# A change to a kernel

A Trainium2 kernel in Tile for eight cores. Each change is traced through the code before it is run; then its result is given, and at the end why.

## The reference

~~~python
import numpy as np
import jax
import jax.numpy as jnp
def _softmax(x, axis=-1):
    return jax.nn.softmax(x, axis=axis)
def _gelu(x):
    return jax.nn.gelu(x, approximate=True)
def _silu(x):
    return jax.nn.silu(x)
def _sigmoid(x):
    return jax.nn.sigmoid(x)
def _layernorm(x, axis=-1, eps=1e-05):
    m = jnp.mean(x, axis=axis, keepdims=True)
    v = jnp.var(x, axis=axis, keepdims=True)
    return (x - m) / jnp.sqrt(v + eps)
def _scatter_add(tgt, idx, src, axis=0):
    return tgt.at[idx].add(src)
def _segment_sum(src, seg, n):
    return jax.ops.segment_sum(src, seg, n)
kernel_name = 'mk_seq_preln_d1_jaxref_r8_db6601'
def setup_float32(seed: int=0):
    np.random.seed(seed)
    _w = jnp.asarray
    def _L0_attn_setup():
        import math
        import jax, jax.numpy as jnp
        import numpy as np
        D_MODEL = 512
        N_HEADS = 32
        N_KV_HEADS = 8
        D_HEAD = D_MODEL // N_HEADS
        GROUP = N_HEADS // N_KV_HEADS
        ROPE = dict(rope_theta=500000.0, factor=32.0, hi_freq_factor=4.0, lo_freq_factor=1.0, original_context_length=1024)
        def _rope_cos_sin(head_dim, pos, dtype):
            idx = jnp.arange(0, head_dim, 2, dtype=jnp.float32) / head_dim
            freq = 1.0 / (2.0 * math.pi) * ROPE['rope_theta'] ** (-idx)
            factor, lo, hi = (ROPE['factor'], ROPE['lo_freq_factor'], ROPE['hi_freq_factor'])
            L0 = ROPE['original_context_length']
            freq_low, freq_high = (lo / L0, hi / L0)
            freq_scaled = jnp.where(freq < freq_low, freq / factor, freq)
            smooth = jnp.clip((L0 * freq - lo) / (hi - lo), 0.0, 1.0)
            freq_smooth = (1.0 - smooth) * (freq / factor) + smooth * freq
            is_mid = (freq >= freq_low) & (freq <= freq_high)
            freq = jnp.where(is_mid, freq_smooth, freq_scaled)
            phase = 2.0 * math.pi * pos.astype(jnp.float32)[:, None] * freq[None, :]
            emb = jnp.concatenate([phase, phase], axis=-1)
            return (jnp.cos(emb).astype(dtype), jnp.sin(emb).astype(dtype))
        def _rotate_half(x):
            h = x.shape[-1] // 2
            return jnp.concatenate([-x[..., h:], x[..., :h]], axis=-1)
        key = jax.random.key(0)
        ks = jax.random.split(key, 5)
        B, T = (1, 256)
        s = 0.02
        return {'resid': jax.random.normal(ks[0], (B, T, D_MODEL), jnp.float32), 'Wq': jax.random.normal(ks[1], (D_MODEL, D_MODEL), jnp.float32) * s, 'Wk': jax.random.normal(ks[2], (D_MODEL, N_KV_HEADS * D_HEAD), jnp.float32) * s, 'Wv': jax.random.normal(ks[3], (D_MODEL, N_KV_HEADS * D_HEAD), jnp.float32) * s, 'Wo': jax.random.normal(ks[4], (D_MODEL, D_MODEL), jnp.float32) * s}
    _L0_attn_in = _L0_attn_setup()
    def _L0_ffn_setup():
        import jax, jax.numpy as jnp
        import numpy as np
        D = 512
        F = 1376
        B, S = (4, 256)
        key = jax.random.key(0)
        k_x, k_g, k_u, k_d = jax.random.split(key, 4)
        scale = 0.02
        return {'x': jax.random.normal(k_x, (B, S, D), dtype=jnp.float32), 'W_gate': jax.random.normal(k_g, (F, D), dtype=jnp.float32) * scale, 'W_up': jax.random.normal(k_u, (F, D), dtype=jnp.float32) * scale, 'W_down': jax.random.normal(k_d, (D, F), dtype=jnp.float32) * scale}
    _L0_ffn_in = _L0_ffn_setup()
    _d = {'L0_attn_resid': _L0_attn_in['resid'], 'L0_attn_Wq': _L0_attn_in['Wq'], 'L0_attn_Wk': _L0_attn_in['Wk'], 'L0_attn_Wv': _L0_attn_in['Wv'], 'L0_attn_Wo': _L0_attn_in['Wo'], 'L0_ffn_W_gate': _L0_ffn_in['W_gate'], 'L0_ffn_W_up': _L0_ffn_in['W_up'], 'L0_ffn_W_down': _L0_ffn_in['W_down']}
    _x0 = _d['L0_attn_resid']
    _d['L0_attn_resid'] = jax.random.normal(jax.random.fold_in(jax.random.key(0), 1), (4, 512, 512), dtype=_x0.dtype)
    del _x0
    return _d
def reference_float32(L0_attn_resid, L0_attn_Wq, L0_attn_Wk, L0_attn_Wv, L0_attn_Wo, L0_ffn_W_gate, L0_ffn_W_up, L0_ffn_W_down):
    def _L0_attn_ref(resid, Wq, Wk, Wv, Wo):
        import math
        import jax, jax.numpy as jnp
        import numpy as np
        D_MODEL = 512
        N_HEADS = 32
        N_KV_HEADS = 8
        D_HEAD = D_MODEL // N_HEADS
        GROUP = N_HEADS // N_KV_HEADS
        ROPE = dict(rope_theta=500000.0, factor=32.0, hi_freq_factor=4.0, lo_freq_factor=1.0, original_context_length=1024)
        def _rope_cos_sin(head_dim, pos, dtype):
            idx = jnp.arange(0, head_dim, 2, dtype=jnp.float32) / head_dim
            freq = 1.0 / (2.0 * math.pi) * ROPE['rope_theta'] ** (-idx)
            factor, lo, hi = (ROPE['factor'], ROPE['lo_freq_factor'], ROPE['hi_freq_factor'])
            L0 = ROPE['original_context_length']
            freq_low, freq_high = (lo / L0, hi / L0)
            freq_scaled = jnp.where(freq < freq_low, freq / factor, freq)
            smooth = jnp.clip((L0 * freq - lo) / (hi - lo), 0.0, 1.0)
            freq_smooth = (1.0 - smooth) * (freq / factor) + smooth * freq
            is_mid = (freq >= freq_low) & (freq <= freq_high)
            freq = jnp.where(is_mid, freq_smooth, freq_scaled)
            phase = 2.0 * math.pi * pos.astype(jnp.float32)[:, None] * freq[None, :]
            emb = jnp.concatenate([phase, phase], axis=-1)
            return (jnp.cos(emb).astype(dtype), jnp.sin(emb).astype(dtype))
        def _rotate_half(x):
            h = x.shape[-1] // 2
            return jnp.concatenate([-x[..., h:], x[..., :h]], axis=-1)
        B, T, _ = resid.shape
        q = (resid @ Wq).reshape(B, T, N_HEADS, D_HEAD).transpose(0, 2, 1, 3)
        k = (resid @ Wk).reshape(B, T, N_KV_HEADS, D_HEAD).transpose(0, 2, 1, 3)
        v = (resid @ Wv).reshape(B, T, N_KV_HEADS, D_HEAD).transpose(0, 2, 1, 3)
        cos, sin = _rope_cos_sin(D_HEAD, jnp.arange(T), resid.dtype)
        cos = cos[None, None]
        sin = sin[None, None]
        q = q * cos + _rotate_half(q) * sin
        k = k * cos + _rotate_half(k) * sin
        qg = q.reshape(B, N_KV_HEADS, GROUP, T, D_HEAD)
        att = jnp.einsum('bhgqd,bhkd->bhgqk', qg.astype(jnp.float32), k.astype(jnp.float32)) / math.sqrt(D_HEAD)
        causal = jnp.tril(jnp.ones((T, T), dtype=bool))
        att = jnp.where(causal[None, None, None], att, -jnp.inf)
        probs = jax.nn.softmax(att, axis=-1).astype(resid.dtype)
        ctx = jnp.einsum('bhgqk,bhkd->bhgqd', probs, v)
        out = ctx.reshape(B, N_HEADS, T, D_HEAD).transpose(0, 2, 1, 3).reshape(B, T, D_MODEL)
        return out @ Wo
    def _L0_ffn_ref(x, W_gate, W_up, W_down):
        import jax, jax.numpy as jnp
        import numpy as np
        D = 512
        F = 1376
        B, S = (4, 256)
        out_shape = x.shape[:-1] + (W_down.shape[0],)
        xt = x.reshape(-1, x.shape[-1])
        up = xt @ W_up.T
        gate = jax.nn.silu(xt @ W_gate.T)
        y = gate * up @ W_down.T
        return y.reshape(out_shape)
    x = L0_attn_resid
    x = x + _L0_attn_ref(_layernorm(x, axis=-1), L0_attn_Wq, L0_attn_Wk, L0_attn_Wv, L0_attn_Wo)
    x = x + _L0_ffn_ref(_layernorm(x, axis=-1), L0_ffn_W_gate, L0_ffn_W_up, L0_ffn_W_down)
    return x
_drawn_inputs = setup_float32
def setup_float32(seed=0):
    import zlib
    import numpy as np
    out = dict(_drawn_inputs(seed))
    spreads = {}
    factors = {'L0_attn_Wq': 8.0, 'L0_attn_Wk': 8.0}
    for name, (base, spread) in spreads.items():
        noise = np.random.default_rng([zlib.crc32(name.encode()), seed]).standard_normal(out[name].shape)
        drawn = base * np.exp(spread * noise) if base else spread * noise
        out[name] = jnp.asarray(drawn.astype(out[name].dtype))
    for name, factor in factors.items():
        out[name] = (out[name] * factor).astype(out[name].dtype)
    return out
def setup_inputs():
    return {k: jnp.asarray(v).astype(jnp.bfloat16) for k, v in setup_float32(0).items()}
def reference(**inputs):
    out = reference_float32(**{k: v.astype(jnp.float32) for k, v in inputs.items()})
    return jax.tree.map(lambda v: v.astype(jnp.bfloat16), out)
~~~

## The kernel

This version passes the check below.

~~~python
import math
import ml_dtypes
import numpy as np
import concourse.bass as bass
from concourse import mybir
ACT = mybir.ActivationFunctionType
ALU = mybir.AluOpType
AX = mybir.AxisListType
BF = mybir.dt.bfloat16
F32 = mybir.dt.float32
NEG = -1.0e30
GROUPS = [list(range(8))]
FT = [128] * 10 + [96]
T_COS, T_SIN, T_CQ, T_MN = 0, 256, 512, 768
T_W = 896
SAFE = 1.0e30
C_ID, C_S, C_RM, C_K1, C_COS, C_SIN = 0, 128, 640, 644, 645, 1157
C_A, C_W = 645, 1669
def input_shard_spec():
    every = ("core_a", "core_b", "hbm")
    return {
        "L0_attn_resid": (("core_a", "core_b"), None, None),
        "L0_ffn_W_gate": (every, None),
        "L0_ffn_W_up": (every, None),
        "L0_ffn_W_down": (every, None),
    }
def _rope_tables(pos):
    theta, factor, hi, lo, l0 = 500000.0, 32.0, 4.0, 1.0, 1024
    f32 = np.float32
    idx = np.arange(0, 16, 2, dtype=f32) / f32(16)
    freq = (f32(1.0 / (2.0 * math.pi)) * np.power(f32(theta), -idx)).astype(f32)
    scaled = np.where(freq < f32(lo / l0), freq / f32(factor), freq)
    smooth = np.clip((f32(l0) * freq - f32(lo)) / f32(hi - lo), 0.0, 1.0).astype(f32)
    fsm = (1.0 - smooth) * (freq / f32(factor)) + smooth * freq
    mid = (freq >= f32(lo / l0)) & (freq <= f32(hi / l0))
    freq = np.where(mid, fsm, scaled).astype(f32)
    phase = (f32(2.0 * math.pi) * pos.astype(f32)[:, None] * freq[None, :]).astype(f32)
    emb = np.concatenate([phase, phase], axis=-1)
    return np.cos(emb), np.sin(emb)
def _shift(pos):
    return np.where(pos == 0, 0.0, np.where(pos < 16, 15.0, np.where(pos < 64, 35.0, 50.0)))
def _tables():
    t = np.zeros((2, 128, T_W), np.float32)
    m = np.zeros((2, 128, 256), np.float32)
    for h in range(2):
        i = np.arange(256)
        pos = 128 * (i // 64) + 64 * h + i % 64
        cos, sin = _rope_tables(pos)
        t[h, :, T_COS : T_COS + 256] = np.tile(cos.T, (8, 1))
        t[h, :, T_SIN : T_SIN + 256] = np.tile(sin.T, (8, 1))
        t[h, 16::32, T_CQ : T_CQ + 256] = -4.0 * _shift(pos)
        p, q = np.arange(128)[:, None], np.arange(128)[None, :] % 64
        m[h] = np.where(np.arange(256)[None, :] <= pos[0:128, None], 0.0, NEG)
        t[h, :, T_MN : T_MN + 128] = np.where(p <= 64 * h + q, 3.0e38, 0.0)
    c = np.zeros((128, C_W), np.float32)
    c[:, C_ID : C_ID + 128] = np.eye(128)
    rot = np.zeros((128, 128), np.float32)
    for g in range(8):
        for d in range(8):
            rot[16 * g + d + 8, 16 * g + d] = -1.0
            rot[16 * g + d, 16 * g + d + 8] = 1.0
    for s in range(2):
        sel = np.zeros((128, 128), np.float32)
        for g in range(s, 8, 2):
            for d in range(16):
                sel[16 * g + d, 32 * (g // 2) + d] = 1.0
        c[:, C_S + 256 * s : C_S + 256 * s + 128] = sel
        c[:, C_S + 256 * s + 128 : C_S + 256 * s + 256] = rot @ sel
    for gi in range(4):
        c[32 * gi : 32 * gi + 32, C_RM + gi] = 1.0
    c[16::32, C_K1] = 1.0
    cos, sin = _rope_tables(np.arange(512))
    c[:, C_COS : C_COS + 512] = np.tile(cos.T, (8, 1))
    c[:, C_SIN : C_SIN + 512] = np.tile(sin.T, (8, 1))
    return tuple(a.astype(ml_dtypes.bfloat16) for a in (t, c, m))
def kernel(tc, ins, outs):
    nc = tc.nc
    x = ins["L0_attn_resid"]
    wq, wk, wv, wo = (ins["L0_attn_W" + n] for n in "qkvo")
    wg, wu, wd = (ins["L0_ffn_W_" + n] for n in ("gate", "up", "down"))
    out = outs[0]
    tab_np, con_np, msk_np = _tables()
    tab_d = nc.inline_tensor(tab_np, name="rope_and_masks")
    con_d = nc.inline_tensor(con_np, name="constants")
    msk_d = nc.inline_tensor(msk_np, name="causal_mask")
    with (
        tc.sbuf_pool(name="sb", bufs=1) as sb,
        tc.sbuf_pool(name="wk2", bufs=2) as w2,
        tc.sbuf_pool(name="wk4", bufs=4) as w4,
        tc.psum_pool(name="psc", bufs=1) as psc,
        tc.psum_pool(name="ps2", bufs=2) as ps2,
        tc.psum_pool(name="psm", bufs=3) as psm,
    ):
        xt = sb.tile([128, 4, 512], BF, name="xt")
        con = sb.tile([128, C_W], BF, name="con")
        wq_s = sb.tile([128, 4, 512], BF, name="wq_s")
        wk_s = sb.tile([128, 4, 128], BF, name="wk_s")
        wv_s = sb.tile([128, 4, 128], BF, name="wv_s")
        wo_s = sb.tile([128, 4, 512], BF, name="wo_s")
        wgn = sb.tile([128, 2, 2, 512], BF, name="wgn")
        wdn = sb.tile([64, 1376], BF, name="wdn")
        tab = sb.tile([128, T_W], BF, name="tab")
        xo = sb.tile([128, 2, 512], BF, name="xo")
        nhalf = sb.tile([128, 4], F32, name="nhalf")
        nc.gpsimd.memset(nhalf[:], -0.5)
        warm = sb.tile([128, 512], BF, name="warm")
        nc.vector.memset(warm[:], 0.0)
        nc.sync.dma_start(out=xt[:, 0, :], in_=x[0, 0:128, :])
        nc.scalar.dma_start(out=xt[:, 1, :], in_=x[0, 128:256, :])
        nc.sync.dma_start(out=wk_s[:], in_=wk.rearrange("(p k) n -> p k n", p=128))
        nc.sync.dma_start(out=con[:, 0:C_A], in_=con_d[:, 0:C_A])
        nc.scalar.dma_start(out=wq_s[:], in_=wq.rearrange("(p k) n -> p k n", p=128))
        nc.scalar.dma_start(out=con[:, C_A:], in_=con_d[:, C_A:])
        nc.sync.dma_start(out=xt[:, 2:4, :], in_=x[0, 256:512, :].rearrange("(j p) d -> p j d", p=128))
        nc.scalar.dma_start(out=wgn[:, 0, 0, :], in_=wg[0:128, :])
        nc.scalar.dma_start(out=wgn[0:44, 0, 1, :], in_=wg[128:172, :])
        h = nc.sync.snap(nc.sync.partition_id() % 2)
        nc.sync.dma_start(out=tab[:], in_=tab_d[bass.ds(h, 1)].rearrange("o p w -> (o p) w"))
        nc.sync.dma_start(out=wgn[:, 1, 0, :], in_=wu[0:128, :])
        nc.sync.dma_start(out=wgn[0:44, 1, 1, :], in_=wu[128:172, :])
        nc.sync.dma_start(out=wdn[:], in_=wd[:, :])
        nc.sync.dma_start(out=wv_s[:], in_=wv.rearrange("(p k) n -> p k n", p=128))
        for jj in range(2):
            nc.sync.dma_start(
                out=xo[64 * jj : 64 * jj + 64, :, :],
                in_=x.rearrange("o (t jj two p) d -> two jj p (o t) d", two=2, p=64, jj=2)[bass.ds(h, 1), jj].rearrange(
                    "o p t d -> (o p) t d"
                ),
            )
        nc.sync.dma_start(out=wo_s[:], in_=wo.rearrange("(k p) n -> p k n", p=128))
        msk = sb.tile([128, 256], BF, name="msk")
        nc.sync.dma_start(out=msk[:], in_=msk_d[bass.ds(h, 1)].rearrange("o p w -> (o p) w"))
        ident = con[:, C_ID : C_ID + 128]
        def warmup(n):
            pw = psc.tile([128, 512], F32, name="cx")
            for _ in range(n):
                nc.tensor.matmul(pw[:], lhsT=warm[:, 0:128], rhs=warm[:], start=True, stop=True)
        vaug = sb.tile([128, 4, 8, 17], BF, name="vaug")
        nc.gpsimd.memset(vaug[:], 1.0)
        mine = sb.tile([128, 2080], BF, name="mine")
        nc.gpsimd.memset(mine[96:128, 2016:2080], 0.0)
        wall = sb.tile([128, 8, 2080], BF, name="wall")
        left = sb.tile([128, 2, 4, 8, 44], BF, name="left")
        pd = []
        for i in range(3):
            t_ = sb.tile([128, 4, 256], BF, name=f"pd{i}")
            nc.vector.memset(t_[:, :, 0:64], 0.0)
            pd.append(t_)
        rmask = sb.tile([128, 5], F32, name="rmask")
        class Norm:
            def __init__(self, srcs, dsts):
                self.srcs, self.dsts, self.n = srcs, dsts, len(srcs)
                self.st = w4.tile([128, 2, 6], F32, name="st")
                self.mv = w4.tile([128, 2, 2], F32, name="mv")
                self.rs = w4.tile([128, 2], F32, name="rs")
            def stats(self, i):
                nc.vector.bn_stats(out=self.st[:, i, :], in_=self.srcs[i])
                nc.vector.bn_aggr(out=self.mv[:, i, :], in_=self.st[:, i, :])
            def power(self):
                n = self.n
                nc.vector.tensor_scalar(
                    out=self.rs[:, 0:n], in0=self.mv[:, 0:n, 1], scalar1=1e-5, scalar2=None, op0=ALU.add
                )
                nc.gpsimd.tensor_tensor(out=self.rs[:, 0:n], in0=self.rs[:, 0:n], in1=nhalf[:, 0:n], op=ALU.pow)
            def apply(self, eng=nc.vector):
                for i in range(self.n):
                    eng.tensor_scalar(
                        out=self.dsts[i],
                        in0=self.srcs[i],
                        scalar1=self.mv[:, i, 0:1],
                        scalar2=self.rs[:, i : i + 1],
                        op0=ALU.subtract,
                        op1=ALU.mult,
                    )
        xT = sb.tile([128, 4, 4, 128], BF, name="xT")
        qa = sb.tile([128, 2, 2, 4, 128], BF, name="qa")
        kz = sb.tile([128, 4, 2, 512], BF, name="kz")
        wq_v = sb.tile([128, 4, 4, 128], BF, name="wq_v")
        class Half:
            def __init__(self, t):
                self.t = t
                self.xn = w2.tile([128, 2, 512], BF, name="xn")
                self.ln = Norm([xt[:, 2 * t, :], xt[:, 2 * t + 1, :]], [self.xn[:, 0, :], self.xn[:, 1, :]])
            def transpose(self, i, copy):
                pt = psm.tile([128, 4, 128], BF, name="mm")
                for k in range(4):
                    nc.tensor.transpose(pt[:, k, :], self.xn[:, i, :].rearrange("p (c k) -> p k c", k=4)[:, k], ident)
                copy(out=xT[:, :, 2 * self.t + i, :], in_=pt[:])
            def kproj(self):
                self.pk = psm.tile([128, 256], F32, name="mm")
                for k in range(4):
                    nc.tensor.matmul(
                        self.pk[:],
                        lhsT=wk_s[:, k, :],
                        rhs=xT[:, k, 2 * self.t : 2 * self.t + 2, :].rearrange("p j q -> p (j q)"),
                        start=k == 0,
                        stop=k == 3,
                    )
            def kab(self):
                self.ab = w2.tile([128, 2, 256], BF, name="abk")
                for r, o in ((0, C_COS + 256 * self.t), (1, C_SIN + 256 * self.t)):
                    nc.vector.tensor_tensor(out=self.ab[:, r], in0=self.pk[:], in1=con[:, o : o + 256], op=ALU.mult)
            def selk(self):
                pp = psm.tile([128, 2, 256], F32, name="mm")
                for s in range(2):
                    for r in range(2):
                        o = C_S + 256 * s + 128 * r
                        nc.tensor.matmul(
                            pp[:, s, :], lhsT=con[:, o : o + 128], rhs=self.ab[:, r], start=r == 0, stop=r == 1
                        )
                self.kp = w2.tile([128, 2, 256], BF, name="kp")
                nc.scalar.activation(out=self.kp[:], in_=pp[:], func=ACT.Identity, bias=rmask[:, 4:5], scale=1.0)
            def kzs(self, gi, eng=nc.vector):
                eng.tensor_scalar(
                    out=kz[:, gi, :, 256 * self.t : 256 * self.t + 256],
                    in0=self.kp[:],
                    scalar1=rmask[:, gi : gi + 1],
                    scalar2=None,
                    op0=ALU.mult,
                )
            def qproj(self):
                self.pq = psm.tile([128, 4, 128], F32, name="mm")
                for hh in range(4):
                    for k in range(4):
                        nc.tensor.matmul(
                            self.pq[:, hh, :],
                            lhsT=wq_v[:, k, hh],
                            rhs=xT[:, k, 2 * self.t : 2 * self.t + 2, bass.ds(hq, 64)],
                            start=k == 0,
                            stop=k == 3,
                        )
                self.qraw = w2.tile([128, 4, 128], BF, name="qraw")
                nc.scalar.copy(out=self.qraw[:], in_=self.pq[:])
            def qab_(self, eng=nc.vector):
                self.qab = w2.tile([128, 2, 4, 128], BF, name="abq")
                for r, o in ((0, T_COS + 128 * self.t), (1, T_SIN + 128 * self.t)):
                    eng.tensor_tensor(
                        out=self.qab[:, r],
                        in0=self.qraw[:],
                        in1=tab[:, o : o + 128].unsqueeze(1).broadcast_to([128, 4, 128]),
                        op=ALU.mult,
                    )
            def selq(self):
                self.ps = []
                for s in range(2):
                    ps = psm.tile([128, 4, 128], F32, name="mm")
                    for r in range(2):
                        o = C_S + 256 * s + 128 * r
                        nc.tensor.matmul(
                            ps.rearrange("p a q -> p (a q)"),
                            lhsT=con[:, o : o + 128],
                            rhs=self.qab[:, r].rearrange("p a q -> p (a q)"),
                            start=r == 0,
                            stop=r == 1,
                        )
                    self.ps.append(ps)
            def qas(self, s):
                o = T_CQ + 128 * self.t
                nc.vector.tensor_tensor(
                    out=qa[:, self.t, s],
                    in0=self.ps[s][:],
                    in1=tab[:, o : o + 128].unsqueeze(1).broadcast_to([128, 4, 128]),
                    op=ALU.add,
                )
            def vproj(self):
                t = self.t
                pv = psm.tile([128, 2, 128], F32, name="mm")
                for i in range(2):
                    for k in range(4):
                        nc.tensor.matmul(
                            pv[:, i, :], lhsT=xT[:, k, 2 * t + i, :], rhs=wv_s[:, k, :], start=k == 0, stop=k == 3
                        )
                return lambda: nc.scalar.copy(
                    out=vaug[:, 2 * t : 2 * t + 2].rearrange("p j g e -> p (j g) e")[:, :, 0:16],
                    in_=pv.rearrange("p j (g d) -> p (j g) d", g=8),
                )
        def weights_gu(i, copy):
            pa = ps2.tile([128, 4, 256], BF, name="sc")
            for k in range(4):
                nc.tensor.transpose(pa[:, k, 0:128], wgn[:, i, 0, 128 * k : 128 * k + 128], ident)
            for k in range(4):
                nc.tensor.transpose(pa[:, k, 128:172], wgn[0:44, i, 1, 128 * k : 128 * k + 128], ident[0:44, 0:44])
            return lambda: copy(
                out=mine[:, 688 * i : 688 * i + 688].rearrange("p (k f) -> p k f", k=4), in_=pa[:, :, 0:172]
            )
        dstd = mine[:, 1376:2080].rearrange("p (i d) -> p i d", i=11)
        wdv = wdn.rearrange("p (r f) -> p r f", r=8)
        stg = sb.tile([64, 352], BF, name="stg")
        def weights_dn():
            pa = psm.tile([128, 11, 64], BF, name="mm")
            for i in range(11):
                src = wdv[:, i, 0:128] if i < 8 else stg[:, 128 * (i - 8) : min(128 * (i - 7), 352)]
                nc.tensor.transpose(pa[0 : FT[i], i, :], src, ident[0:64, 0:64])
            def evac():
                nc.scalar.mul(out=dstd[:, 0:10, :], in_=pa[:, 0:10], mul=0.5)
                nc.scalar.mul(out=dstd[0:96, 10, :], in_=pa[0:96, 10], mul=0.5)
            return evac
        def gather():
            with tc.collective(replica_groups=GROUPS, shared_outs=[wall[:]], sems=1) as cc:
                inc = cc.remote_dma_broadcast_einops(wall[:], mine[:], remote_sem=cc.sems[0], repeat="R p f -> S p R f")
                cc.wait_inc(cc.sems[0], inc, acquire=[wall[:]])
            for w in range(2):
                nc.gpsimd.tensor_copy(
                    out=left[:, w],
                    in_=wall[:, :, 688 * w : 688 * w + 688].rearrange("p r (k f) -> p k r f", k=4)[:, :, :, 128:172],
                )
        ctxn = sb.tile([128, 2, 512], BF, name="ctxn")
        rng = sb.tile([128, 4, 16], F32, name="rng")
        state = {"pd": 0}
        state.update(cx=None, pend=None)
        def context(t, s, gi, ptiles, pt):
            g = 2 * gi + s
            nc.vector.tensor_tensor(
                out=pt[:, :, 64:192],
                in0=pt[:, :, 64:192],
                in1=tab[:, T_MN : T_MN + 128].unsqueeze(1).broadcast_to([128, 4, 128]),
                op=ALU.min,
            )
            if gi == 0:
                state["cx"] = psc.tile([128, 16, 17], F32, name="cx")
            cx = state["cx"]
            for hh in range(4):
                for kb, p in enumerate(ptiles):
                    nc.tensor.matmul(
                        cx[:, 4 * gi + hh, :],
                        lhsT=p[:, hh, :],
                        rhs=vaug[:, kb, g, :],
                        start=kb == 0,
                        stop=kb == len(ptiles) - 1,
                    )
            if gi < 3:
                return
            rc = w2.tile([128, 16], F32, name="rc")
            nc.vector.reciprocal(out=rc[:], in_=cx[:, :, 16])
            nc.vector.tensor_tensor(out=rng[:, 2 * t + s, :], in0=cx[:, :, 16], in1=rc[:], op=ALU.max)
            nc.vector.tensor_tensor(
                out=ctxn[:, t, :].rearrange("p (gi s e) -> p gi s e", gi=4, s=2)[:, :, s, :].rearrange(
                    "p gi (hh d) -> p gi hh d", hh=4
                ),
                in0=cx[:, :, 0:16].rearrange("p (gi hh) d -> p gi hh d", gi=4),
                in1=rc.rearrange("p (gi hh) -> p gi hh", gi=4).unsqueeze(3).broadcast_to([128, 4, 4, 16]),
                op=ALU.mult,
            )
        def flush():
            if state["pend"]:
                context(*state["pend"])
                state["pend"] = None
        def step(t, s, gi):
            ptiles = []
            if t:
                sc = ps2.tile([128, 1024], F32, name="sc")
                for kb in range(2):
                    nc.tensor.matmul(
                        sc[:, 512 * kb : 512 * kb + 512],
                        lhsT=kz[:, gi, s, 128 * kb : 128 * kb + 128],
                        rhs=qa[:, t, s].rearrange("p a q -> p (a q)"),
                        start=True,
                        stop=True,
                    )
                p = w4.tile([128, 2, 4, 128], BF, name="p")
                nc.scalar.activation(out=p.rearrange("p k h q -> p (k h q)"), in_=sc[:], func=ACT.Exp, scale=0.25)
                ptiles += [p[:, 0], p[:, 1]]
            k0 = kz[:, gi, s, 256 * t : 256 * t + 128]
            k1 = kz[:, gi, s, 256 * t + 128 : 256 * t + 256]
            sd = ps2.tile([128, 3, 256], F32, name="sc")
            for i, (kk, q0) in enumerate(((k1, 64), (k0, 0), (k0, 64))):
                nc.tensor.matmul(sd[:, i], lhsT=kk, rhs=qa[:, t, s, :, q0 : q0 + 64], start=True, stop=True)
            pt = pd[state["pd"] % 3]
            state["pd"] += 1
            nc.scalar.activation(
                out=pt[:, :, 64:256].rearrange("p h (b q) -> p b h q", b=3),
                in_=sd.rearrange("p b (h q) -> p b h q", h=4),
                func=ACT.Exp,
                scale=0.25,
            )
            flush()
            ptiles += [pt[:, :, 128:256], pt[:, :, 0:128]]
            state["pend"] = (t, s, gi, ptiles, pt)
        y = sb.tile([128, 2, 512], BF, name="y")
        recv = sb.tile([128, 2, 8, 512], BF, name="recv")
        def tail(t, again=False):
            ctxT = w2.tile([128, 4, 128], BF, name="ctxT")
            pt = psm.tile([128, 4, 128], BF, name="mm")
            for k in range(4):
                nc.tensor.transpose(pt[:, k, :], ctxn[:, t, 128 * k : 128 * k + 128], ident)
            nc.vector.tensor_copy(out=ctxT[:], in_=pt[:])
            po = psm.tile([128, 512], F32, name="mm")
            for k in range(4):
                nc.tensor.matmul(po[:], lhsT=ctxT[:, k, :], rhs=wo_s[:, k, :], start=k == 0, stop=k == 3)
            yield
            x1 = w2.tile([128, 512], F32, name="x1")
            nc.vector.tensor_tensor(out=x1[:], in0=po[:], in1=xo[:, t, :], op=ALU.add)
            x2 = w2.tile([128, 512], BF, name="x2")
            ln = Norm([x1[:]], [x2[:]])
            ln.stats(0)
            ln.power()
            ln.apply()
            x2T = w2.tile([128, 4, 128], BF, name="x2T")
            pt = psm.tile([128, 4, 128], BF, name="mm")
            for k in range(4):
                nc.tensor.transpose(pt[:, k, :], x2[:, 128 * k : 128 * k + 128], ident)
            nc.vector.tensor_copy(out=x2T[:], in_=pt[:])
            yield
            hT = w2.tile([128, 11, 128], BF, name="hT")
            py = psm.tile([128, 512], F32, name="mm")
            def down(i0, i1):
                for i in range(i0, i1):
                    m = FT[i]
                    nc.tensor.matmul(
                        py[:],
                        lhsT=hT[0:m, i, :],
                        rhs=wall[0:m, :, 1376 + 64 * i : 1376 + 64 * i + 64],
                        start=i == 0,
                        stop=i == 10,
                    )
            groups = ((0, 2), (2, 4), (4, 6), (6, 8), (8, 10), (10, 11))
            for n_, (i0, i1) in enumerate(groups):
                m, n = FT[i0], i1 - i0
                if t or n_ >= 4:
                    pgu = ps2.tile([128, 2, 2, 128], F32, name="sc")
                else:
                    pgu = psm.tile([128, 2, 2, 128], F32, name="mm")
                for w in range(2):
                    for i in range(i0, i1):
                        for k in range(4):
                            if i < 8:
                                lt = wall[:, i, 688 * w + 172 * k : 688 * w + 172 * k + 128]
                            else:
                                lt = left[:, w, k].rearrange("p r f -> p (r f)")[:, 128 * (i - 8) : 128 * (i - 8) + FT[i]]
                            nc.tensor.matmul(
                                pgu[0:m, w, i - i0, :], lhsT=lt, rhs=x2T[:, k, :], start=k == 0, stop=k == 3
                            )
                th = w2.tile([128, 2, 128], BF, name="th")
                ga = w2.tile([128, 2, 128], BF, name="ga")
                nc.scalar.activation(out=th[0:m, 0:n], in_=pgu[0:m, 0, 0:n], func=ACT.Tanh, scale=0.5)
                if n_:
                    down(*groups[n_ - 1])
                nc.vector.scalar_tensor_tensor(
                    out=ga[0:m, 0:n], in0=th[0:m, 0:n], scalar=1.0, in1=pgu[0:m, 0, 0:n], op0=ALU.add, op1=ALU.mult
                )
                nc.vector.tensor_tensor(out=hT[0:m, i0:i1, :], in0=ga[0:m, 0:n], in1=pgu[0:m, 1, 0:n], op=ALU.mult)
                yield
            down(*groups[-1])
            nc.vector.tensor_tensor(out=y[:, t, :], in0=py[:], in1=x1[:], op=ALU.add)
            with tc.collective(replica_groups=GROUPS, shared_outs=[recv[:, t]], sems=1) as cc:
                inc = cc.remote_dma_broadcast_einops(
                    recv[:, t], y[:, t, :], remote_sem=cc.sems[0], repeat="R p f -> S p R f"
                )
                cc.wait_inc(cc.sems[0], inc, acquire=[recv[:, t]])
            ov = out.rearrange("b (t jj h p) d -> t jj h p b d", t=2, jj=2, h=2)
            for jj in range(2):
                for hh in range(2):
                    (nc.gpsimd if again else nc.sync).dma_start(
                        out=ov[t, jj, hh],
                        in_=recv[64 * jj : 64 * jj + 64, t].rearrange("p (b h) d -> h p b d", h=2)[hh],
                    )
        E = mybir.EngineType
        pcopy = nc.gpsimd.tensor_copy
        h0, h1 = Half(0), Half(1)
        with tc.manual_schedule(engines={E.PE, E.DVE, E.Activation, E.Pool}):
            hq = nc.tensor.snap(64 * (nc.tensor.partition_id() % 2))
            warmup(11)
            h0.ln.stats(0)
            h0.ln.stats(1)
            h0.ln.power()
            h0.ln.apply()
            nc.vector.tensor_copy(out=rmask[:], in_=con[:, C_RM : C_RM + 5])
            for k in range(4):
                (pcopy if k % 2 else nc.scalar.copy)(
                    out=wq_v[:, k].rearrange("p hh (g e) -> p hh g e", g=8),
                    in_=wq_s[:, k, :].rearrange("p (g hh e) -> p hh g e", g=8, hh=4),
                )
            h0.transpose(0, nc.scalar.copy)
            h0.transpose(1, nc.vector.tensor_copy)
            warmup(1)
            h0.kproj()
            h0.qproj()
            h0.kab()
            pcopy(out=stg.rearrange("p (r f) -> p r f", r=8), in_=wdv[:, :, 128:172])
            h1.ln.stats(0)
            e0 = weights_gu(0, nc.scalar.copy)
            h0.selk()
            h0.qab_()
            e0()
            e1 = weights_gu(1, nc.scalar.copy)
            h0.selq()
            h0.kzs(0)
            h0.kzs(1)
            e1()
            h0.qas(0)
            step(0, 0, 0)
            v0 = h0.vproj()
            v0()
            h1.ln.stats(1)
            h1.ln.power()
            h0.qas(1)
            h0.kzs(2)
            h0.kzs(3)
            step(0, 0, 1)
            h1.ln.apply()
            dn = weights_dn()
            step(0, 0, 2)
            dn()
            h1.transpose(0, nc.vector.tensor_copy)
            h1.transpose(1, nc.scalar.copy)
            step(0, 0, 3)
            h1.kproj()
            h1.kab()
            h1.qproj()
            step(0, 1, 0)
            h1.selk()
            v1 = h1.vproj()
            h1.qab_()
            step(0, 1, 1)
            h1.selq()
            h1.kzs(0)
            step(0, 1, 2)
            v1()
            h1.qas(0)
            h1.kzs(1)
            step(0, 1, 3)
            h1.kzs(2)
            h1.kzs(3)
        gather()
        h1.qas(1)
        def drive(gen, n):
            for _ in range(n):
                next(gen, None)
        t0, t1 = tail(0), tail(1)
        for i in range(8):
            step(1, i // 4, i % 4)
            if i >= 2:
                drive(t0, 1)
        flush()
        drive(t1, 2)
        okp = sb.tile([128, 65], F32, name="okp")
        ok = sb.tile([128, 16], BF, name="ok")
        oks = sb.tile([128, 8, 16], BF, name="oks")
        nc.gpsimd.memset(ok[:], 1.0)
        nc.vector.tensor_scalar(
            out=okp[:, 0:64], in0=rng.rearrange("p a b -> p (a b)"), scalar1=SAFE, scalar2=None, op0=ALU.is_le
        )
        nc.vector.tensor_reduce(out=ok[:, 0:1], in_=okp[:, 0:64], axis=AX.X, op=ALU.min)
        with tc.collective(replica_groups=GROUPS, shared_outs=[oks[:]], sems=1) as cc:
            inc = cc.remote_dma_broadcast_einops(oks[:], ok[:], remote_sem=cc.sems[0], repeat="R p f -> S p R f")
            cc.wait_inc(cc.sems[0], inc, acquire=[oks[:]])
        drive(t0, 99)
        drive(t1, 4)
        nc.vector.tensor_reduce(out=okp[:, 64:65], in_=oks.rearrange("p r f -> p (r f)"), axis=AX.X, op=ALU.min)
        one = sb.tile([128, 1], F32, name="one")
        nc.vector.memset(one[:], 1.0)
        pc = psc.tile([128, 16, 17], F32, name="cx")
        nc.tensor.matmul(pc[0:1, 0, 0:1], lhsT=okp[:, 64:65], rhs=one[:], start=True, stop=True)
        flag = sb.tile([1, 1], mybir.dt.int32, name="flag")
        nc.vector.tensor_scalar(out=flag[:], in0=pc[0:1, 0, 0:1], scalar1=127.5, scalar2=None, op0=ALU.is_lt)
        drive(t1, 99)
        def true_max():
            ident32 = sb.tile([128, 128], F32, name="ident32")
            nc.vector.tensor_copy(out=ident32[:], in_=ident)
            dm = sb.tile([128, 4, 32], F32, name="dm")
            nc.vector.memset(dm[:], 0.0)
            for t in range(2):
                n = 256 * (t + 1)
                for s in range(2):
                    for hh in range(4):
                        for gi in range(4):
                            ps = psm.tile([128, 512], F32, name="mm")
                            nc.tensor.matmul(ps[:, 0:n], lhsT=qa[:, t, s, hh, :], rhs=kz[:, gi, s, 0:n], start=True, stop=False)
                            nc.tensor.matmul(ps[:, n - 256 : n], lhsT=ident, rhs=msk[:], start=False, stop=True)
                            nc.vector.tensor_reduce(
                                out=dm[:, gi, 16:17], in_=ps[:, 0:n], axis=AX.X, op=ALU.max, negate=True
                            )
                        pt = psm.tile([128, 128], F32, name="mm")
                        nc.tensor.transpose(pt[:], dm.rearrange("p g e -> p (g e)"), ident32[:])
                        nc.vector.tensor_tensor(
                            out=qa[:, t, s, hh, :], in0=qa[:, t, s, hh, :], in1=pt[:], op=ALU.add
                        )
        bad = nc.values_load(flag[:], engines=(E.PE, E.DVE, E.Activation, E.Pool))
        with tc.If(bad != 0):
            true_max()
            for t in range(2):
                for i in range(8):
                    step(t, i // 4, i % 4)
                flush()
                drive(tail(t, True), 99)
~~~

## The check

Each version is built for the chip and then run in the instruction-level simulator with its race detector on. The run must end, and the outputs must be finite and agree with the reference within bounds. A version can fail by a data race, a semaphore race, a deadlock, NaN or inf, wrong values, a read of memory that it has not written, or a refusal by the build. The simulator fills memory that was never written with NaN and refuses most reads of bytes that still belong to an earlier tile. Tile gives a tile its slot at its first write; tiles of one tag take their slots in the order in which the code first writes them, while other ready work may be reordered; a deadlock over slots is found when the kernel is built. The race detector takes semaphore waits and drains, with what follows from them, as order. Queue order serves between TensorE's matmuls and transposes, except in the row-tile case below; on another engine it does not order a compute instruction's write after an earlier compute instruction's read, whatever the distance. It also counts as data races, when nothing orders them, two engines on one PSUM bank and 32-partition quadrant, reads included; two matmuls from different row tiles of one tiling mode into one bank and quadrant; and two Pool instructions in which different Q7 cores both read or both write the same 16 partitions, the cores being counted from each operand's start partition. A wait on an engine's compute instruction covers its earlier compute instructions. Most reads of SBUF or PSUM bytes last written under another tensor's name are refused, padding included.

## Change 1, to the kernel above

~~~diff
--- before.py
+++ after.py
@@ -38,7 +38,7 @@
     emb = np.concatenate([phase, phase], axis=-1)
     return np.cos(emb), np.sin(emb)
 def _shift(pos):
-    return np.where(pos == 0, 0.0, np.where(pos < 16, 15.0, np.where(pos < 64, 35.0, 50.0)))
+    return np.where(pos == 0, 0.0, np.where(pos < 16, 15.0, np.where(pos < 64, 35.0, 600)))
 def _tables():
     t = np.zeros((2, 128, T_W), np.float32)
     m = np.zeros((2, 128, 256), np.float32)
~~~

### Trace

1. The diff has one hunk. In `_shift`, the last branch (`pos >= 64`) changes from 50.0 to 600. Only the constant `t[h, 16::32, T_CQ : T_CQ + 256] = -4.0 * _shift(pos)` depends on it. It reaches `tab`, then `qa` through `qas`, then the scores. No shape, pool tag, bank, semaphore or index moves.

2. Is the new number legal and exact? `np.where` mixes 35.0 with 600 and gives a float array. The table entry is -4 × 600 = -2400. In bf16 the spacing between 2048 and 4096 is 16, and 2400 = 150 × 16, so it is exact. The inline tensor keeps its size, which closes this.

3. Which rows carry it? `pos = 128 * (i // 64) + 64 * h + i % 64`. For h=0, i=0..63 gives 0..63, with shifts 0, 15 or 35; i=64 gives 128, shift 600. For h=1, i=0 gives 64, already shift 600. For t=1, i=128 gives 256 or 320, all 600. Every core therefore has rows with the new shift.

4. What does exp return there? `kp` gets bias `rmask[:, 4:5]`, which is 1 on rows 16::32, and `kzs` keeps that 1 in the group's own 32 rows. Each score is thus q·k - 2400, and `scale=0.25` makes the exponent q·k/4 - 600. With weights of 0.02 × 8 over 512 normalized inputs, a q or k element has a spread of about 3.6. A 16-term product then has a spread of about 52, or 13 after the quarter. Even a score of 100 leaves -500, while the smallest fp32 or bf16 subnormal is near exp(-103). Every probability in these rows is exactly 0.

5. Does the denominator survive? `vaug` column 16 is 1.0, so `cx[:, :, 16]` is the sum of the probabilities, here 0. `nc.vector.reciprocal(out=rc[:], in_=cx[:, :, 16])` gives inf. `rng` takes max(0, inf) = inf. The context product multiplies `cx[:, :, 0:16]` = 0 by inf, so `ctxn` receives NaN. This first happens at t=0, s=0, gi=3, in the context flushed by `step(0, 1, 0)`, on all cores.

6. Does the guard recover? `okp` tests `rng <= SAFE` with SAFE 1e30. Inf fails, giving 0, and the min puts 0 in `ok[:, 0:1]`. The broadcast carries it to all cores. The `oks` minimum is 0 on the affected partitions, so the ones-matmul sums to less than 127.5 and `flag` becomes 1. All eight cores take `tc.If(bad != 0)`, so no core waits alone in the collectives inside it.

7. Is the fallback arithmetic right? `true_max` forms the scores again, with -2400 included, and adds `msk` to the last 256 keys: keys 0..255 for t=0 and 256..511 for t=1. That is the correct causal window. The negated maximum is 2400 - m, put in `dm[:, gi, 16:17]`. After the transpose it lies on row 32·gi+16, the row that holds -2400. The sum is -m in fp32, rounded once to bf16. That rounding is common to numerator and denominator and cancels. The second pass then has visible exponents near or below 0 and a positive sum.

8. Would old NaN leak into the second pass? `context` rewrites both s halves of `ctxn[:, t]`. `tail(t, True)` makes its `x1`, `x2`, `hT` and `y` anew, and the PSUM chains begin with `start=True`. `recv[:, t]` and the output are rewritten by `(nc.gpsimd if again else nc.sync).dma_start`. The final output would be finite and near the reference. Wrong values is not the leading fault.

9. What passes through the machine before the flag? The ordinary tails run regardless: `drive(t0, 1)` begins at i=2, and `drive(t0, 99)` and `drive(t1, 99)` run before `values_load`. NaN from `ctxn` goes through the transpose, the Wo matmul, `x1`, bn_stats, pow, Tanh and `y`, and is broadcast and written to `out`. The fallback repairs the result only afterwards.

10. Orders and slots: the fallback is the same code as before but is now executed. Its accesses are to tiles that Tile tracks, and its slots were settled when the kernel was built. The value-dependent branch is the same on all cores, so no deadlock shows. How the collectives order a second fill of `recv` lies in unseen code.

11. Weighing: the inf at the reciprocal and the NaN in `ctxn` are certain on every schedule and are met before any fallback instruction. The check names NaN or inf as a failure. The opposing possibility is that only final outputs are tested for finiteness, in which case steps 6 to 8 give a right result. The forecast is a stop for inf or NaN on the way, with a substantial chance of a pass through `true_max`.

Verdict before the run: it produces NaN or inf (chance of passing: 42 in 100).

### Result

The version produced NaN or inf.

~~~text
concourse.bass_interp.WorkerFailure: Worker process crashed during simulation: 1 (exit code 1), 2 (exit code 1), 3 (exit code 1), 4 (exit code 1), 5 (exit code 1), 6 (exit code 1), 7 (exit code 1), 8 (exit code 1)
Worker 1 raised bass_rust.NonfiniteError: rc_423 has 1024 nonfinite elements, 50%
(The other workers' errors are in this exception's `raised`, and on stderr.)
~~~

## Trying a fix

Step 5 found this. `rc_423` is an `rc` tile of 128 × 16 = 2048 elements; its 1024 nonfinite ones fill 64 rows, as shift 600 predicts on an h=0 core. Flooring the divisor keeps 600 and leaves `rng` above `SAFE`, so the fallback still runs.

~~~diff
--- before.py
+++ after.py
@@ -332,5 +332,6 @@
                 return
             rc = w2.tile([128, 16], F32, name="rc")
-            nc.vector.reciprocal(out=rc[:], in_=cx[:, :, 16])
+            nc.vector.tensor_scalar(out=rc[:], in0=cx[:, :, 16], scalar1=1e-35, scalar2=None, op0=ALU.max)
+            nc.vector.reciprocal(out=rc[:], in_=rc[:])
             nc.vector.tensor_tensor(out=rng[:, 2 * t + s, :], in0=cx[:, :, 16], in1=rc[:], op=ALU.max)
             nc.vector.tensor_tensor(
~~~

A zero sum now gives `rc` about 1e35, `ctxn` 0 and `rng` above 1e30, so the first pass stays finite and `flag` sends all cores into `true_max`. Sums from the second pass lie far above the floor. The new risk is that the fallback now executes: an ordering fault there, or `ACT.Exp` overflowing on a future key before the mask, for early rows with a low causal maximum. Both seem less likely than a pass. Chance of passing: 72 in 100.

The patched version passed the check.

The run confirms that with the floor the check passes with 600 kept; it was not run on a chip. No print shows `flag`, but the first pass leaves the attention term zero where the sum is zero, so right outputs point to `true_max()`. The patch makes the division finite, and adds one vector instruction per `rc`. It does not cure the underflow: the sums are still 0 in the first pass, whose result is thrown away because 600, not the floor, sends every core through the fallback. By the code the unpatched version would reach the same fallback if nothing objected to the inf, so the patch mainly quiets the check. The forecast's two risks did not show.

## Why change 1 failed

The rule comes from the message: a nonfinite value in a tile, even an intermediate one, can stop the run. A sum of probabilities must therefore be kept above 0 before `nc.vector.reciprocal`, by a suitable shift or by a floor, not only judged afterwards through `rng`.

In the kernel above, the shift of 50 protected the same reciprocal, because exp of a row's best score less 50 is not zero.

On a chip only the checker objects: inf in `rng` exceeds `SAFE`, and the code recomputes the outputs in the fallback (not run).

The trace in hindsight. Step 5 decided it. Step 4's estimate of the spread holds: 0.16 × √512 is about 3.6, the product's spread about 52, a quarter of it 13. Two side remarks are false, though the forecast does not rest on them. Step 4 gives exp(-103) for bf16 as well as fp32, but the smallest bf16 subnormal is 2^-133, near exp(-92); -500 is far below either. Step 8 says that `dma_start` rewrites `recv[:, t]`, but that DMA only reads it and writes `out`; `remote_dma_broadcast_einops` is what refills `recv[:, t]`. The first result settles step 11's doubt: an intermediate inf stops the run even though a fallback would follow. The NaN in `ctxn` of steps 5 and 9 was never run, since the first run stopped at `rc` and the patched version makes 0 there. The patched version's pass bears out the recovery of steps 6 to 8 from a finite first pass, and with it the second filling of `recv` that step 10 left to unseen code; it does not test a recovery from NaN.

To carry over. When a fixed softmax shift is raised, check whether exp of a row's best score less the shift still leaves a nonzero sum before the reciprocal; a fallback that later detects inf does not satisfy a checker that refuses inf in the intermediate tile.
